# A change to a kernel

A Trainium2 kernel in Tile for eight cores. Each change is traced through the code before it is run; then its result is given, and at the end why.

## The inputs

From the reference program:

~~~python
kernel_name = 'mk_seq_preln_d1_jaxref_r8_7f64cf'
_drawn_inputs = setup_float32
def setup_float32(seed: int=0):
    np.random.seed(seed)
    _w = jnp.asarray
    def _L0_attn_setup():
        import jax, jax.numpy as jnp
        import numpy as np
        B, S, D, H = (2, 256, 256, 16)
        HD = D // H
        def _alibi_slopes(num_heads):
            ratio = 2.0 ** (-8.0 / num_heads)
            return ratio ** jnp.arange(1, num_heads + 1, dtype=jnp.float32)
        key = jax.random.key(0)
        ks = jax.random.split(key, 9)
        sd = 1.0 / np.sqrt(D)
        inp = {'x': jax.random.normal(ks[0], (B, S, D), dtype=jnp.float32)}
        for i, name in enumerate(['Wq', 'Wk', 'Wv', 'Wo']):
            inp[name] = jax.random.normal(ks[1 + i], (D, D), dtype=jnp.float32) * sd
        for i, name in enumerate(['bq', 'bk', 'bv', 'bo']):
            inp[name] = jax.random.normal(ks[5 + i], (D,), dtype=jnp.float32) * 0.02
        return inp
    _L0_attn_in = _L0_attn_setup()
    def _L0_ffn_setup():
        import jax, jax.numpy as jnp
        import numpy as np
        EPS = 1e-08
        def _quantize(w):
            gamma = jnp.mean(jnp.abs(w))
            return jnp.clip(jnp.round(w / (gamma + EPS)), -1.0, 1.0)
        def _bitlinear(x, w):
            return jnp.matmul(x, _quantize(w).T)
        key = jax.random.key(0)
        k1, k2, k3, k4 = jax.random.split(key, 4)
        d, h = (256, 704)
        x = jax.random.normal(k1, (4, 256, d), dtype=jnp.float32)
        w1 = jax.random.normal(k2, (h, d), dtype=jnp.float32)
        w2 = jax.random.normal(k3, (h, d), dtype=jnp.float32)
        w3 = jax.random.normal(k4, (d, h), dtype=jnp.float32)
        return {'x': x, 'w1': w1, 'w2': w2, 'w3': w3}
    _L0_ffn_in = _L0_ffn_setup()
    _d = {'L0_attn_x': _L0_attn_in['x'], 'L0_attn_Wq': _L0_attn_in['Wq'], 'L0_attn_bq': _L0_attn_in['bq'], 'L0_attn_Wk': _L0_attn_in['Wk'], 'L0_attn_bk': _L0_attn_in['bk'], 'L0_attn_Wv': _L0_attn_in['Wv'], 'L0_attn_bv': _L0_attn_in['bv'], 'L0_attn_Wo': _L0_attn_in['Wo'], 'L0_attn_bo': _L0_attn_in['bo'], 'L0_ffn_w1': _L0_ffn_in['w1'], 'L0_ffn_w2': _L0_ffn_in['w2'], 'L0_ffn_w3': _L0_ffn_in['w3']}
    _x0 = _d['L0_attn_x']
    _d['L0_attn_x'] = jax.random.normal(jax.random.fold_in(jax.random.key(0), 1), (1, 2048, 256), dtype=_x0.dtype)
    del _x0
    return _d
def setup_float32(seed=0):
    import zlib
    import numpy as np
    out = dict(_drawn_inputs(seed))
    spreads = {}
    factors = {'L0_attn_bq': 6.572, 'L0_attn_bk': 8.0}
    for name, (base, spread) in spreads.items():
        noise = np.random.default_rng([zlib.crc32(name.encode()), seed]).standard_normal(out[name].shape)
        drawn = base * np.exp(spread * noise) if base else spread * noise
        out[name] = jnp.asarray(drawn.astype(out[name].dtype))
    for name, factor in factors.items():
        out[name] = (out[name] * factor).astype(out[name].dtype)
    return out
def setup_inputs():
    return {k: jnp.asarray(v).astype(jnp.bfloat16) for k, v in setup_float32(0).items()}
~~~

## The kernel

This version passes the check below. Parts that the changes do not touch are left out, as marked.

~~~python
import contextlib
import numpy as np
import ml_dtypes
import concourse.bass as bass
from concourse import mybir
BF = mybir.dt.bfloat16
F32 = mybir.dt.float32
I32 = mybir.dt.int32
ALU = mybir.AluOpType
ACTF = mybir.ActivationFunctionType
AX = mybir.AxisListType
S, D, H, HD = 2048, 256, 16, 16
NCH, CH = 4, 512
FF = 704
CA = 224
NWARM = 26
FREE0 = {"PE": 17.1, "ACT": 17.8, "DVE": 18.6, "POOL": 19.1, "SP": 17.0}
TQ0 = 18.0
TX = 18.2
TWL = 22.6
TR5 = 19.4
SD, TD, AD = 0.54, 0.11, 0.31
PRN = (5.0, 11.0, 22.0, -50.0)
SHIFT = 40.0
GROUPS = [list(range(8))]
def input_shard_spec():
    return {}
def _split_bf16(v, n):
    out = []
    r = np.asarray(v, np.float64)
    for _ in range(n):
        a = r.astype(ml_dtypes.bfloat16)
        out.append(a)
        r = r - a.astype(np.float64)
    return out
def _tables():
# ... lines 37 to 42 left out
    for c in range(8):
        for h in range(2):
# ... lines 45 to 48 left out
            aug[c, 1, h, 17] = aug[c, 1, h, 19] = slo
            for k, part in enumerate(_split_bf16(-su * j - SHIFT, 3)):
                aug[c, 1, h, 20 + k] = part
    p = np.arange(128)
    tri = np.where(p[:, None] > p[None, :], -1e30, 0.0)
    return aug.reshape(8, 128, S), np.concatenate([np.eye(128), p[:, None] <= p[None, :], tri], 1).astype(ml_dtypes.bfloat16)
class _Task:
    __slots__ = ("eng", "dur", "deps", "fn", "prio", "alloc", "uses", "end", "idx")
class _Sched:
    LAT = 0.18
    PE_SCALE = 0.66
    FILL = 0.07
    def __init__(self, free, pools):
        self.free = dict(free)
        self.pools = {p: (n, []) for p, n in pools.items()}
        self.tasks = []
        self.users = {}
    def add(self, eng, dur, fn, deps=(), prio=0.0, alloc=(), uses=()):
        t = _Task()
        t.eng, t.dur, t.fn, t.prio = eng, dur * (self.PE_SCALE if eng == "PE" else 1.0), fn, prio
        t.deps = [d if isinstance(d, tuple) else (d, None) for d in deps]
        t.alloc, t.uses, t.end, t.idx = list(alloc), [a[1] for a in alloc] + list(uses), None, len(self.tasks)
        for u in t.uses:
            self.users.setdefault(u, []).append(t)
        self.tasks.append(t)
        return t
    def _ready(self, t):
        est = self.free[t.eng]
        for d, lat in t.deps:
            if isinstance(d, float):
# ... lines 79 to 82 left out
            if lat is None:
                lat = self.LAT if d.eng != t.eng else {"DVE": 0.1, "ACT": 0.14}.get(t.eng, 0.0)
            est = max(est, d.end + lat)
        need = {}
        for p, _ in t.alloc:
            need[p] = need.get(p, 0) + 1
        for p, k in need.items():
            n, hist = self.pools[p]
            for key in hist[:len(hist) - n + k] if len(hist) + k > n else ():
                for u in self.users[key]:
                    if u.end is None:
                        return None
                    est = max(est, u.end + (self.LAT if u.eng != t.eng else 0.0))
        return est
    def run(self, filler=None):
        left = list(self.tasks)
        log = []
        while left:
            best = {}
            for t in left:
                e = self._ready(t)
                if e is not None:
                    best.setdefault(t.eng, []).append((e, t))
            assert best, [x.idx for x in left][:20]
            eng = min(best, key=lambda k: min(e for e, _ in best[k]))
            lo = min(e for e, _ in best[eng])
            e, t = min(((e, t) for e, t in best[eng] if e <= lo + 0.12), key=lambda x: (x[1].prio, x[1].idx))
            if eng == "PE" and filler and not any(p == "cx" for p, _ in t.alloc):
                filler(int((e - self.free[eng] - 0.02) / self.FILL))
            t.end = e + t.dur
            self.free[eng] = t.end
            for p, key in t.alloc:
                self.pools[p][1].append(key)
# ... lines 116 to 119 left out
def _slope_rows():
    j = np.arange(S) - (S - 1.0)
    t = np.zeros((H, 3, S), ml_dtypes.bfloat16)
    for h in range(H):
        s = float(np.float32(2.0 ** (-8.0 / H)) ** np.float32(h + 1))
        for k, part in enumerate(_split_bf16(s * j, 3)):
            t[h, k] = part
    return t
def _layer_with_row_max(tc, ins, out, cst_d, srow_d):
    nc = tc.nc
    x = ins["L0_attn_x"][0]
    NT = S // 128
    with contextlib.ExitStack() as st:
        con = st.enter_context(tc.tile_pool(name="s_con", bufs=1))
        wk = st.enter_context(tc.tile_pool(name="s_wk", bufs=2))
        pbig = st.enter_context(tc.psum_pool(name="s_big", bufs=1))
        psm = st.enter_context(tc.psum_pool(name="s_sm", bufs=2))
        def ct(shape, dt, name):
            return con.tile(shape, dt, name=name)
        cst = ct([128, 256], BF, "s_cst")
        nc.sync.dma_start(out=cst[:, 0:128], in_=cst_d[:, 0:128])
        nc.sync.dma_start(out=cst[:, 128:256], in_=cst_d[:, 256:384])
        ident, tri = cst[:, 0:128], cst[:, 128:256]
        ones = ct([128, 128], BF, "s_ones")
# ... lines 144 to 150 left out
        def layernorm(src, dst):
            stt = wk.tile([128, 6], F32, name="s_stt")
            mv = wk.tile([128, 2], F32, name="s_mv")
            sd = wk.tile([128, 2], F32, name="s_sd")
            nc.vector.bn_stats(out=stt[:], in_=src)
            nc.vector.bn_aggr(out=mv[:], in_=stt[:])
            nc.scalar.activation(sd[:, 0:1], mv[:, 1:2], ACTF.Ln, bias=eps[:])
            nc.scalar.activation(sd[:, 1:2], sd[:, 0:1], ACTF.Exp, scale=-0.5)
            nc.vector.tensor_scalar(out=dst, in0=src, scalar1=mv[:, 0:1], scalar2=sd[:, 1:2], op0=ALU.subtract, op1=ALU.mult)
        def transposed(src, dst):
            tp = psm.tile([128, 2, 128], BF, name="s_tp", tag="s")
            for k in range(2):
                nc.tensor.transpose(tp[:, k], src[:, 128 * k:128 * k + 128], ident)
            nc.vector.tensor_copy(out=dst, in_=tp[:])
        for t in range(NT):
            xt = wk.tile([128, D], BF, name="s_x")
            nc.sync.dma_start(out=xt[:], in_=x[128 * t:128 * t + 128])
            xn = wk.tile([128, D], BF, name="s_xn")
            layernorm(xt[:], xn[:])
            transposed(xn, xnT[:, :, 128 * t:128 * t + 128])
        with tc.For_i(0, H) as h:
            w = wk.tile([128, 3, 2, 16], BF, name="s_w")
            b = wk.tile([1, 3, 16], BF, name="s_b")
            for i, n in enumerate("qkv"):
                nc.sync.dma_start(out=w[:, i], in_=ins["L0_attn_W" + n].rearrange("(k p) d -> p k d", k=2)[:, :, bass.ds(h * 16, 16)])
                nc.sync.dma_start(out=b[:, i], in_=ins["L0_attn_b" + n].rearrange("(o d) -> o d", o=1)[:, bass.ds(h * 16, 16)])
            sl = wk.tile([3, S], BF, name="s_sl")
            nc.sync.dma_start(out=sl[:], in_=srow_d[bass.ds(h, 1)].squeeze(0))
            for i, f in ((0, 0.25),):
                nc.vector.tensor_scalar(out=w[:, i], in0=w[:, i], scalar1=f, scalar2=None, op0=ALU.mult)
                nc.vector.tensor_scalar(out=b[:, i], in0=b[:, i], scalar1=f, scalar2=None, op0=ALU.mult)
            on = wk.tile([1, 512], BF, name="s_on")
            nc.vector.memset(on[:], 1.0)
            qk = wk.tile([16, 2, S], BF, name="s_qk")
            for i in range(2):
                for c in range(4):
                    p = psm.tile([16, 512], F32, name="s_p", tag="s")
# ... lines 188 to 191 left out
            v = wk.tile([128, NT, 17], BF, name="s_v")
            nc.vector.memset(v[:], 1.0)
            for t in range(NT):
                p = psm.tile([128, 16], F32, name="s_pv", tag="s")
# ... lines 196 to 199 left out
            for t in range(NT):
                n = 128 * (t + 1)
                sc = pbig.tile([128, S], F32, name="s_sc", tag="b")
# ... lines 203 to 208 left out
                mx = wk.tile([128, 2], F32, name="s_mx")
                nc.vector.tensor_reduce(out=mx[:, 0:1], in_=sc[:, 0:n], axis=AX.X, op=ALU.max)
                nc.vector.tensor_scalar(out=mx[:, 1:2], in0=mx[:, 0:1], scalar1=-1.0, scalar2=None, op0=ALU.mult)
                pr = wk.tile([128, S], BF, name="s_pr")
                nc.scalar.activation(pr[:, 0:n], sc[:, 0:n], ACTF.Exp, bias=mx[:, 1:2])
                pT = wk.tile([128, S], BF, name="s_pT")
                for a in range(0, t + 1, 4):
                    m = min(4, t + 1 - a)
                    tp = psm.tile([128, 512], BF, name="s_tq", tag="s")
# ... lines 218 to 220 left out
                cx = psm.tile([128, 17], F32, name="s_cx", tag="s")
                for kb in range(t + 1):
                    nc.tensor.matmul(cx[:], lhsT=pT[:, 128 * kb:128 * kb + 128], rhs=v[:, kb], start=(kb == 0), stop=(kb == t))
                rz = wk.tile([128, 1], F32, name="s_rz")
                nc.vector.reciprocal(out=rz[:], in_=cx[:, 16:17])
                nc.vector.tensor_scalar(out=ctx[:, t, bass.ds(h * 16, 16)], in0=cx[:, 0:16], scalar1=rz[:], scalar2=None, op0=ALU.mult)
        wst = ct([128, 2, D], BF, "s_wo")
        nc.sync.dma_start(out=wst[:], in_=ins["L0_attn_Wo"].rearrange("(k p) d -> p k d", k=2))
        bo = ct([1, D], BF, "s_bo")
        nc.sync.dma_start(out=bo[:], in_=ins["L0_attn_bo"].rearrange("(o d) -> o d", o=1))
        wT = ct([128, 2, 2, FF], BF, "s_wT")
        w3T = ct([128, 6, D], BF, "s_w3T")
        for i, n in enumerate(("w1", "w2", "w3")):
            P, A, B = (88, 8, D) if i < 2 else (128, 2, FF)
            wr = ct([P, A, B], BF, f"s_r{n}")
            nc.sync.dma_start(out=wr[:], in_=ins["L0_ffn_" + n].rearrange("(a p) d -> p a d", p=P))
            sm = ct([P, 2], F32, f"s_sm{n}")
            nc.vector.tensor_reduce(out=sm[:, 0:1], in_=wr[:], axis=AX.XY, op=ALU.add, apply_absolute_value=True)
            tot = psm.tile([128, 1], F32, name="s_tot", tag="s")
            nc.tensor.matmul(tot[:], lhsT=onesf[0:P, :], rhs=sm[:, 0:1], start=True, stop=True)
            th = ct([128, 2], F32, f"s_th{n}")
            nc.vector.tensor_scalar(out=th[:, 0:1], in0=tot[:], scalar1=1.0 / (FF * D), scalar2=1e-8, op0=ALU.mult, op1=ALU.add)
# ... lines 243 to 248 left out
            if i < 2:
                for a in range(8):
                    tp = psm.tile([128, 2, 88], BF, name="s_tw", tag="s")
# ... lines 252 to 254 left out
            else:
                for m in range(6):
                    pp = 128 if m < 5 else 64
                    tp = psm.tile([128, 2, 128], BF, name="s_t3", tag="s")
# ... lines 259 to 261 left out
        for t in range(NT):
            xt = wk.tile([128, D], BF, name="s_x")
            nc.sync.dma_start(out=xt[:], in_=x[128 * t:128 * t + 128])
            cT = wk.tile([128, 2, 128], BF, name="s_cT")
            transposed(ctx[:, t], cT[:])
            po = psm.tile([128, D], F32, name="s_po", tag="s")
# ... lines 268 to 270 left out
            y = wk.tile([128, D], F32, name="s_y")
            nc.vector.tensor_tensor(out=y[:], in0=po[:], in1=xt[:], op=ALU.add)
            xn = wk.tile([128, D], BF, name="s_xn")
            layernorm(y[:], xn[:])
            x2T = wk.tile([128, 2, 128], BF, name="s_x2T")
            transposed(xn, x2T[:])
            hd = wk.tile([128, 6, 128], BF, name="s_hd")
            for m in range(6):
                pp = 128 if m < 5 else 64
                f = psm.tile([128, 2, 128], F32, name="s_f", tag="s")
                for i in range(2):
                    for k in range(2):
                        nc.tensor.matmul(f[0:pp, i], lhsT=wT[:, k, i, 128 * m:128 * m + pp], rhs=x2T[:, k], start=(k == 0), stop=(k == 1))
                g = wk.tile([128, 128], F32, name="s_g")
                nc.scalar.activation(g[0:pp], f[0:pp, 0], ACTF.Tanh, scale=0.5)
                nc.vector.scalar_tensor_tensor(out=hd[0:pp, m], in0=g[0:pp], scalar=1.0, in1=f[0:pp, 1], op0=ALU.add, op1=ALU.mult)
            p2 = psm.tile([128, D], F32, name="s_p2", tag="s")
            for m in range(6):
                pp = 128 if m < 5 else 64
                nc.tensor.matmul(p2[:], lhsT=hd[0:pp, m], rhs=w3T[0:pp, m], start=(m == 0), stop=(m == 5))
            ob = wk.tile([128, D], BF, name="s_ob")
            nc.vector.scalar_tensor_tensor(out=ob[:], in0=p2[:], scalar=0.5, in1=y[:], op0=ALU.mult, op1=ALU.add)
            nc.sync.dma_start(out=out[128 * t:128 * t + 128, :], in_=ob[:])
def kernel(tc, ins, outs):
    nc = tc.nc
    x = ins["L0_attn_x"][0]
    out = outs[0][0]
    aug_np, cst_np = _tables()
    aug_d = nc.inline_tensor(aug_np, name="t_aug")
    cst_d = nc.inline_tensor(cst_np, name="t_cst")
    srow_d = nc.inline_tensor(_slope_rows(), name="t_srow")
    pid = nc.partition_id()
    def own(ap):
        return ap[bass.ds(pid, 1)].squeeze(0)
    keep = contextlib.ExitStack()
    flagp = keep.enter_context(tc.tile_pool(name="flagp", bufs=1))
    flag = flagp.tile([1, 1], I32, name="flag")
    with contextlib.ExitStack() as st:
        con = st.enter_context(tc.tile_pool(name="con", bufs=1))
        wk = st.enter_context(tc.tile_pool(name="wk", bufs=2))
        pP = st.enter_context(tc.tile_pool(name="pP", bufs=5))
        psc = st.enter_context(tc.psum_pool(name="psc", bufs=3))
        pctx = st.enter_context(tc.psum_pool(name="pctx", bufs=1))
        pm = st.enter_context(tc.psum_pool(name="pm", bufs=1))
        def ct(shape, dt, name):
            return con.tile(shape, dt, name=name)
        xg = [ct([128, 2, 512], BF, f"xg{c}") for c in range(2)]
        xg2 = ct([128, 2, 2, 512], BF, "xg2")
        gsum = ct([1, 8, 4], F32, "gsum")
        w12g = ct([128, 8, 2, 2, 88], BF, "w12g")
        w3g = ct([128, 8, 6, 32], BF, "w3g")
        gcnt = ct([1, 8, 4], F32, "gcnt")
        cA = ct([128, 2, 128], BF, "cA")
        cB = [ct([128, 2, 64], BF, f"cB{c}") for c in range(2)]
        oA = ct([128, 8, D], BF, "oA")
        oB = [ct([64, 8, D], BF, f"oB{c}") for c in range(2)]
        shared = [t[:] for t in [xg[1], xg2, gsum, w12g, w3g, gcnt, cA, oA] + cB + oB]
        st.enter_context(tc.manual_schedule())
        cc = st.enter_context(tc.collective(replica_groups=GROUPS, sems=12, shared_outs=shared))
        sem = dict(zip(("x1", "x2", "ws", "w", "c0", "c1", "c2", "c3", "oA", "oB0", "oB1", "g"), cc.sems))
        xo = [ct([128, D], BF, f"xo{a}") for a in range(2)]
        xown = own(x.rearrange("(c s p) d -> s c p d", s=8, p=64))
        xl = ct([128, 4, D], BF, "xl")
        wst = ct([128, 3, 2, 32], BF, "wst")
        wsrc = [own(ins[n].rearrange("(k p) (s e) -> s p k e", p=128, s=8)) for n in ("L0_attn_Wq", "L0_attn_Wk", "L0_attn_Wv")]
        cst = ct([128, 256], BF, "cst")
        ident = cst[:, 0:128]
        keep01 = cst[:, 128:256]
        bcb = ct([128, 1], BF, "bcb")
        nc.gpsimd.memset(bcb[:], 0.0)
        aug = [ct([128, CH], BF, f"aug{c}") for c in range(NCH)]
        asrc = own(aug_d)
        w12s = ct([128, 2, D], BF, "w12s")
        w3s = ct([32, FF], BF, "w3s")
        wo = ct([128, 2, D], BF, "wo")
        bvt = ct([128, 2], BF, "bvt")
        bo = ct([1, D], BF, "bo")
        xB = ct([64, 2, D], BF, "xB")
        def load_aug(c):
            nc.sync.dma_start(out=aug[c][:], in_=asrc[:, c * CH:(c + 1) * CH])
        for t, eng in ((0, nc.sync), (2, nc.scalar)):
            eng.dma_start(out=xl[:, t:t + 2], in_=x[128 * t:128 * t + 256].rearrange("(t p) d -> p t d", p=128))
        nc.sync.dma_start(out=xo[0][0:64], in_=xown[1])
        nc.scalar.preload_act_table_set("exp_and_others")
        nc.scalar.dma_start(out=cst[:], in_=cst_d[:, 0:256])
        nc.sync.dma_start(out=wst[:, 1], in_=wsrc[1])
        nc.sync.dma_start(out=wst[:, 0], in_=wsrc[0])
        load_aug(0)
        for q, n in enumerate(("L0_attn_bk", "L0_attn_bq")):
            src = own(ins[n].rearrange("(s h e o) -> s h e o", s=8, h=2, o=1))
            for h in range(2):
                (nc.sync if q else nc.scalar).dma_start(out=bcb[64 * q + 32 * h:64 * q + 32 * h + 16], in_=src[h])
        for c2 in range(2):
            nc.sync.dma_start(out=xo[1][64 * c2:64 * c2 + 64], in_=xown[2 + c2])
        nc.sync.dma_start(out=wst[:, 2], in_=wsrc[2])
        load_aug(1)
        mhalf = ct([128, 2], F32, "mhalf")
        nc.gpsimd.memset(mhalf[:], -0.5)
        wkq = ct([128, 2, 2, 2, 32], BF, "wkq")
        nc.gpsimd.memset(wkq[:], 0.0)
        bscl = ct([128, 1], F32, "bscl")
        nc.gpsimd.memset(bscl[0:64], 1.0)
        nc.gpsimd.memset(bscl[64:128], 0.25)
        vaug = [ct([128, 4, 2, 17], BF, f"vaug{c}") for c in range(NCH)]
        for c in range(NCH):
            nc.gpsimd.memset(vaug[c][:], 1.0)
# ... lines 377 to 382 left out
        KQ = [ct([128, CH], BF, f"KQ{c}") for c in range(NCH)]
        KR = [ct([128, CH], BF, f"KR{c}") for c in range(NCH)]
        QR = [ct([128, CH], BF, f"QR{c}") for c in range(NCH)]
# ... lines 386 to 388 left out
        stt = ct([128, 6, 6], F32, "stt")
        mv = ct([128, 6, 2], F32, "mv")
        rs = ct([128, 6, 2], F32, "rs")
        xnl = ct([128, 4, D], BF, "xnl")
        nmr = ct([128, 4], F32, "nmr")
        def stats(i, src):
            P = src.shape[0]
            nc.vector.bn_stats(out=stt[0:P, i], in_=src)
            nc.vector.bn_aggr(out=mv[0:P, i], in_=stt[0:P, i])
        def rstd(a, b):
            P = 64 if a == 4 else 128
            nc.vector.tensor_scalar(out=rs[0:P, a:b, 0], in0=mv[0:P, a:b, 1], scalar1=1e-5, scalar2=None, op0=ALU.add)
            nc.gpsimd.tensor_tensor(out=rs[0:P, a:b, 1], in0=rs[0:P, a:b, 0], in1=mhalf[0:P, 0:b - a], op=ALU.pow)
        def apply(eng, i, src, dst):
            P = dst.shape[0]
            eng.tensor_scalar(out=dst, in0=src, scalar1=mv[0:P, i, 0:1], scalar2=rs[0:P, i, 1:2], op0=ALU.subtract, op1=ALU.mult)
        def nm(a, b):
            nc.vector.scalar_tensor_tensor(out=nmr[:, a:b], in0=mv[:, a:b, 0], scalar=-1.0, in1=rs[:, a:b, 1], op0=ALU.mult, op1=ALU.mult)
        def act_apply(t):
            nc.scalar.activation(xnl[:, t], xl[:, t], ACTF.Identity, bias=nmr[:, t:t + 1], scale=rs[:, t, 1:2])
        pkA = psc.tile([128, CA], F32, name="pkA", tag="sc")
        pkB = pm.tile([128, CH - CA], F32, name="pkB", tag="m")
        def ln_first():
# ... lines 412 to 426 left out
            tps = [psc.tile([128, 512], BF, name=f"tpx{k}", tag="sc") for k in range(2)]
# ... lines 428 to 433 left out
            tp = pctx.tile([128, 2, 64], BF, name="tp", tag="cx")
# ... lines 435 to 440 left out
            cc.wait_inc(sem["x1"], 16, acquire=[xg[1][:]])
            for i, n in enumerate(("L0_ffn_w1", "L0_ffn_w2")):
                nc.gpsimd.dma_start(out=w12s[0:88, i], in_=own(ins[n].rearrange("(s p) d -> s p d", s=8)))
            nc.gpsimd.dma_start(out=w3s[:], in_=own(ins["L0_ffn_w3"].rearrange("(s p) f -> s p f", s=8)))
            for pk, a, b in ((pkA, 0, CA), (pkB, CA, CH)):
                nc.tensor.matmul(pk[:], lhsT=ident, rhs=aug[0][:, a:b], start=True, stop=False)
            nc.vector.tensor_tensor(out=bcol[:], in0=bcb[:], in1=bscl[:], op=ALU.mult)
            for k in range(2):
                for pk, a, b in ((pkA, 0, CA), (pkB, CA, CH)):
                    nc.tensor.matmul(pk[:], lhsT=wkq[:, k].rearrange("p a b c -> p (a b c)"), rhs=xnT(0, k)[:, a:b], start=False, stop=(k == 1))
            for dst, r in ((KQ[0], slice(0, 64)), (QR[0], slice(64, 128))):
                nc.scalar.activation(dst[0:64, 0:CA], pkA[r], ACTF.Identity, bias=bcol[r])
                nc.vector.tensor_scalar(out=dst[0:64, CA:CH], in0=pkB[r], scalar1=bcol[r], scalar2=None, op0=ALU.add)
            live["t"] = pctx.tile([128, 512], F32, name="warm2", tag="cx")
            junk(4)
            stats(5, xo[1][:])
            rstd(5, 6)
        def xnT(c, k):
            return xg[c][:, k] if c < 2 else xg2[:, c - 2, k]
        zz = ct([128, 512], BF, "zz")
        nc.vector.memset(zz[:], 0.0)
        live = {"t": pctx.tile([128, 512], F32, name="warm", tag="cx")}
        def junk(n, cols=256, first=True):
            for i in range(n):
                nc.tensor.matmul(live["t"][:, 256:256 + cols], lhsT=zz[:, 0:128], rhs=zz[:, 0:cols], start=first, stop=first, skip_group_check=True)
# ... lines 466 to 469 left out
        add = sch.add
        V, T, A, PO, SP = nc.vector, nc.tensor, nc.scalar, nc.gpsimd, nc.sync
        tl = {}
        def ps(key, pool, shape, dt, name):
            p, tag = pool_of[pool]
            tl[key] = p.tile(shape, dt, name=name, tag=tag)
            return tl[key]
        def later(f, *a, **k):
            return lambda: f(*a, **k)
        def send(deps, prio, dst, src, name, inc, **pat):
            def fn():
                for d_, s_ in zip(dst, src):
                    cc.remote_dma_broadcast_einops(d_, s_, remote_sem=sem[name], **pat)
                cc.wait_inc(sem[name], inc, acquire=acq)
            acq = [d_ for d_ in dst]
            return add("POOL", 0.3 * len(dst), fn, deps, prio)
        W = 2.1
        QK, VV, KD, KRT, QR1, KR1 = {}, {}, {}, [], [], []
        QK[0] = [TQ0]
        def wk2(k):
            return wkq[:, k].rearrange("p a b c -> p (a b c)")
        def proj1(dep, prio):
            def aug0():
                a_ = ps("p1a", "sc", [128, CA], F32, "p1a")
                T.matmul(a_[:], lhsT=ident, rhs=aug[1][:, 0:CA], start=True, stop=False)
            def mk(k):
                if k == 0:
                    ps("p1b", "m", [128, CH - CA], F32, "p1b")
                T.matmul(tl["p1a"][:], lhsT=wk2(k), rhs=xnT(1, k)[:, 0:CA], start=False, stop=(k == 1))
                T.matmul(tl["p1b"][:], lhsT=wk2(k), rhs=xnT(1, k)[:, CA:CH], start=(k == 0), stop=(k == 1))
            t0 = add("PE", 0.15, aug0, [dep], prio, alloc=[("sc", "p1a")])
            t1 = add("PE", 0.43, later(mk, 0), [t0, dep], prio, alloc=[("m", "p1b")], uses=["p1a"])
            t2 = add("PE", 0.43, later(mk, 1), [t1], prio, uses=["p1a", "p1b"])
            r = []
            for dst, rr in ((KQ[1], slice(0, 64)), (QR[1], slice(64, 128))):
                r.append(add("ACT", 0.3, lambda dst=dst, rr=rr: A.activation(dst[0:64, 0:CA], tl["p1a"][rr], ACTF.Identity, bias=bcol[rr]), [t2], prio, uses=["p1a"]))
                r.append(add("DVE", 0.46, lambda dst=dst, rr=rr: V.scalar_tensor_tensor(out=dst[0:64, CA:CH], in0=tl["p1b"][rr], scalar=bcol[rr], in1=aug[1][rr, CA:CH], op0=ALU.add, op1=ALU.add), [t2], prio, uses=["p1b"]))
            QK[1] = r
            for dst, src, q in ((QR[1], QR[1], QR1), (KR[1], KQ[1], KR1)):
                q.append((add("SP", 0.55, later(SP.dma_start, out=dst[64:128], in_=src[0:64]), r, prio + 0.5), 1.9))
        def proj(c, dep, prio):
            key = f"kq{c}"
            def mk(k):
                if k == 0:
                    ps(key, "m", [128, 512], F32, "psm")
                T.matmul(tl[key][:], lhsT=wk2(k), rhs=xnT(c, k), start=(k == 0), stop=(k == 1))
            t1 = add("PE", 0.43, later(mk, 0), [dep], prio, alloc=[("m", key)])
            t2 = add("PE", 0.43, later(mk, 1), [t1], prio, uses=[key])
            e = add("DVE", 0.66, lambda: V.scalar_tensor_tensor(out=KQ[c][:], in0=tl[key][:], scalar=bcol[:], in1=aug[c][:], op0=ALU.add, op1=ALU.add), [t2, LD[f"aug{c}"]], prio, uses=[key])
            r = []
            for dst, src in ((QR[c][0:64], KQ[c][64:128]), (QR[c][64:128], KQ[c][64:128]), (KR[c][64:128], KQ[c][0:64])):
                r.append((add("SP", 0.55, later(SP.dma_start, out=dst, in_=src), [e], prio), 1.9))
            QK[c], KD[c] = r[:2], [e, r[2]]
        def proj_v(c, deps, prio):
            key = f"v{c}"
            def mk():
                pv = ps(key, "m", [128, 4, 32], F32, "pv")
                for t in range(4):
                    for k in range(2):
                        T.matmul(pv[:, t], lhsT=xnT(c, k)[:, 128 * t:128 * t + 128], rhs=wst[:, 2, k], start=(k == 0), stop=(k == 1))
            t = add("PE", 0.25, mk, deps, prio, alloc=[("m", key)])
            VV[c] = add("DVE", 0.2, lambda: V.tensor_copy(out=vaug[c][:, :, :, 0:16], in_=tl[key][:].rearrange("p t (h e) -> p t h e", h=2)), [t], prio, uses=[key])
        glist = []
        for c in range(NCH):
# ... lines 534 to 537 left out
            gs = [banks[i:i + 2] for i in range(0, len(banks), 2)]
            for i, g in enumerate(gs):
                glist.append((c, g, i == 0, i == len(gs) - 1))
        G = len(glist)
# ... lines 542 to 545 left out
        def scores(gis):
# ... lines 547 to 549 left out
            for gi in gis:
                c, g, _, _ = glist[gi]
                sc, rep = tl["s", gi], gi - gis[0]
                for b, pieces in enumerate(g):
                    off = 0
                    for (h, kb, q0) in pieces:
# ... lines 556 to 561 left out
        def mask(gi, off):
            p = tl["p", gi][:, :, off:off + 128]
            V.tensor_tensor(out=p, in0=p, in1=keep01.unsqueeze(1).broadcast_to([128, 2, 128]), op=ALU.mult)
        def width(gi):
            return sum(512 - q0 for (_, _, q0) in glist[gi][1][0])
        def expo(gi):
            w = width(gi)
            pt = tl["p", gi] = pP.tile([128, 2, 512], BF, name="pt")
            A.activation(pt[:, :, 0:w], tl["s", gi][:, :, 0:w], ACTF.Exp)
        def av(gi):
# ... lines 572 to 575 left out
            cx = tl["cx", c]
            for b, pieces in enumerate(g):
                off = 0
                for (h, kb, q0) in pieces:
# ... lines 580 to 585 left out
        def attention(c):
# ... lines 587 to 593 left out
            for gp in gps:
                deps = list(QK[c][:1] if c > 1 and len(gp) == 1 else QK[c])
                for i, gi in enumerate(gp):
                    for q in {kb // 4 for pieces in glist[gi][1] for (_, kb, _) in pieces}:
                        deps += KD[q][:1] if q > 1 else QK[q]
# ... lines 599 to 618 left out
        def normalise(c, dep, gi):
# ... lines 620 to 625 left out
                dep = add("DVE", 0.21, lambda: V.tensor_copy(out=cs[:], in_=tl["cx", c][:, :, :, 0:17]), [dep], gi - 3.0, uses=[("cx", c)])
            else:
                u = [("cx", c)]
            def src():
                return cs if cs is not None else tl["cx", c]
            t1 = add("DVE", 0.12, lambda: V.reciprocal(out=rz, in_=src()[:, :, :, 16:17]), [dep], pr, uses=u)
            t2 = add("DVE", 0.2, lambda: V.tensor_tensor(out=cn[:], in0=src()[:, :, :, 0:16], in1=rz.broadcast_to([128, 4, 2, 16]), op=ALU.mult), [t1], pr, uses=u)
            key = f"ct{c}"
            pool = "m" if c < NCH - 1 else "sc"
            def tr():
                tp = ps(key, pool, [32, 512], BF, "tpc")
                for t in range(4):
                    T.transpose(tp[:, t * 128:(t + 1) * 128], cn[:, t].rearrange("p h e -> p (h e)"), ident)
            t3 = add("PE", 0.4, tr, [t2], pr, alloc=[(pool, key)])
            t4 = add("DVE", 0.33, lambda: V.tensor_copy(out=cT[c][:], in_=tl[key][:]), [t3], pr, uses=[key])
            dst = cA[:, :, 64 * (1 - c):64 * (2 - c)] if c < 2 else cB[c - 2][:]
            def fn():
                for h in range(2):
                    cc.remote_dma_broadcast_einops(dst[:, h], cT[c][16 * h:16 * h + 16], remote_sem=sem[f"c{c}"], rearrange="R p (S f) -> S (R p) f")
                cc.wait_inc(sem[f"c{c}"], 32, acquire=[dst])
            CTX[c] = (add("POOL", 0.6, fn, [t4], pr), W if c < NCH - 1 else 1.4)
            CTX[c, "rz"], CTX[c, "tr"], CTX[c, "ev"] = t1, t3, t4
        wth = ct([128, 8], F32, "wth")
# ... lines 649 to 661 left out
        WG = {}
        def ffn_weights():
            sums, wl = [], [TWL]
            for d_, s_, du in ((wa12[:], w12s[0:88].rearrange("p i d -> p (i d)"), 0.2), (wa3[:], w3s[:], 0.25)):
                sums.append(add("DVE", du, later(V.tensor_scalar, out=d_.bitcast(I16), in0=s_.bitcast(I16), scalar1=0x7FFF, scalar2=None, op0=ALU.bitwise_and), wl, 4.0))
            def s1():
                pa = ps("pa", "m", [128, 4], F32, "pa")
                for i in range(2):
                    for k in range(2):
                        T.matmul(pa[:, i:i + 1], lhsT=wa12[:, i * D + 128 * k:i * D + 128 * k + 128], rhs=ones[0:88, 0:1], start=(k == 0), stop=(k == 1), skip_group_check=True)
                for m in range(6):
                    n = 128 if m < 5 else 64
                    T.matmul(pa[0:n, 2:3], lhsT=wa3[:, 128 * m:128 * m + n], rhs=ones[0:32, 0:1], start=(m == 0), stop=(m == 5), skip_group_check=True)
            t = add("PE", 0.4, s1, sums, 3.5, alloc=[("m", "pa")])
            t = add("DVE", 0.07, lambda: V.tensor_copy(out=wab[:, 0:3], in_=tl["pa"][:, 0:3]), [t], 3.5, uses=["pa"])
            t = add("PE", 0.1, lambda: T.matmul(ps("p1", "m", [1, 4], F32, "ps1")[:], lhsT=onesf[:, 0:1], rhs=wab[:], start=True, stop=True), [t], 5.0, alloc=[("m", "p1")])
            ws = ct([1, 4], F32, "ws")
            t = add("DVE", 0.07, lambda: V.tensor_copy(out=ws[:], in_=tl["p1"][:]), [t], 5.0, uses=["p1"])
            t = send([t], 5.0, [gsum[:]], [ws[:]], "ws", 16, repeat="R p f -> S p R f")
            t = add("DVE", 0.1, lambda: V.tensor_reduce(out=gsr[:], in_=gsum[:].rearrange("p r f -> p f r"), axis=AX.X, op=ALU.add), [(t, W)], 8.0)
            t = add("PE", 0.1, lambda: T.matmul(ps("p2", "m", [128, 4], F32, "ps2")[:], lhsT=onesf[0:1, :], rhs=gsr[:], start=True, stop=True), [t], 8.0, alloc=[("m", "p2")])
            t = add("DVE", 0.07, lambda: V.tensor_scalar(out=wth[:, 0:3], in0=tl["p2"][:, 0:3], scalar1=1.0 / (FF * D), scalar2=1e-8, op0=ALU.mult, op1=ALU.add), [t], 8.0, uses=["p2"])
            t0 = add("DVE", 0.07, lambda: V.tensor_scalar(out=wth[:, 3:6], in0=wth[:, 0:3], scalar1=-0.5, scalar2=None, op0=ALU.mult), [t], 8.0)
            t = add("DVE", 0.07, lambda: V.tensor_scalar(out=wth[:, 0:3], in0=wth[:, 0:3], scalar1=0.5, scalar2=None, op0=ALU.mult), [t0], 8.0)
            q = []
            for i, s_, t_, d_, P, da, db in ((2, w3s[:], tmp3[:], w3r[:], 32, 0.31, 0.86), (0, w12s[0:88, 0], tmp[:, 0], w12q[:, 0], 88, 0.2, 0.4), (1, w12s[0:88, 1], tmp[:, 1], w12q[:, 1], 88, 0.2, 0.4)):
                u = add("DVE", da, later(V.tensor_scalar, out=t_, in0=s_, scalar1=wth[0:P, 3 + i:4 + i], scalar2=None, op0=ALU.is_lt), [t], 9.0)
                q.append(add("DVE", db, later(V.scalar_tensor_tensor, out=d_, in0=s_, scalar=wth[0:P, i:i + 1], in1=t_, op0=ALU.is_gt, op1=ALU.subtract), [u], 9.0))
            pm_ = []
            for a, b, m in ((0, 80, 5), (80, 88, 1)):
                dv = w3q[:, 8 * a:8 * b].rearrange("p (m r e) -> p r m e", m=m, r=8)
                pm_.append(add("POOL", 0.7 if m == 5 else 0.13, later(PO.tensor_copy, out=dv, in_=w3r[:].rearrange("p (r h) -> p r h", r=8)[:, :, a:b].rearrange("p r (m e) -> p r m e", m=m)), [q[0]], 9.0))
            def tr():
                tp = ps("tpw", "m", [128, 2, 2, 88], BF, "tpw")
                for k in range(2):
                    for i in range(2):
                        T.transpose(tp[:, k, i], w12q[:, i, k * 128:(k + 1) * 128], ident[0:88, 0:88])
            t = add("PE", 0.3, tr, q[1:], 11.0, alloc=[("m", "tpw")])
            o1 = add("DVE", 0.25, lambda: V.tensor_copy(out=w12o[:], in_=tl["tpw"][:]), [t], 11.0, uses=["tpw"])
            def tr3():
                tp = ps("tpv", "m", [128, 6, 32], BF, "tpv")
                for m in range(6):
                    n = 16 if m < 5 else 8
                    T.transpose(tp[0:8 * n, m], w3q[:, 128 * m:128 * m + 8 * n], ident[0:32, 0:32])
            def ev3():
                V.tensor_copy(out=w3o[:, 0:5], in_=tl["tpv"][:, 0:5])
                V.tensor_copy(out=w3o[0:64, 5], in_=tl["tpv"][0:64, 5])
            t = add("PE", 0.25, tr3, pm_, 12.0, alloc=[("m", "tpv")])
            o2 = add("DVE", 0.25, ev3, [t], 12.0, uses=["tpv"])
            def snd():
                cc.remote_dma_broadcast_einops(w12g[:].rearrange("p s k i h -> p s (k i h)"), w12o[:].rearrange("p k i h -> p (k i h)"), remote_sem=sem["w"], repeat="R p f -> S p R f")
                cc.remote_dma_broadcast_einops(w3g[:].rearrange("p s m d -> p s (m d)"), w3o[:].rearrange("p m d -> p (m d)"), remote_sem=sem["w"], repeat="R p f -> S p R f")
                cc.wait_inc(sem["w"], 32, acquire=[w12g[:], w3g[:]])
            t = add("POOL", 0.6, snd, [o1, o2], 12.0)
            loc = []
            for i in range(2):
                for k in range(2):
                    loc.append(add("POOL", 0.76, later(PO.tensor_copy, out=w12T[:, k, i, 0:640].rearrange("p (m r e) -> p r m e", m=5, r=8), in_=w12g[:, :, k, i, 0:80].rearrange("p r (m e) -> p r m e", m=5)), [(t, W + 0.5)], 17.0))
                    loc.append(add("POOL", 0.1, later(PO.tensor_copy, out=w12T[:, k, i, 640:704].rearrange("p (r e) -> p r e", r=8), in_=w12g[:, :, k, i, 80:88]), [(t, W + 0.5)], 17.0))
            WG["T"], WG["g"] = loc, (t, W + 0.5)
        xbA = ct([128, D], F32, "xbA")
        xbB = ct([64, 2, D], F32, "xbB")
        XB, BVB = [], []
# ... lines 725 to 728 left out
            b = [add("DVE", 0.16, later(V.tensor_scalar, out=bvb[:, h], in0=ones[:], scalar1=bvt[:, h:h + 1], scalar2=None, op0=ALU.mult), [LD[f"bv{h}"]], pr) for h in range(2)]
            def mk(h):
                if h == 0:
                    ps("pbb", "m", [128, D], F32, "pbb")
                T.matmul(tl["pbb"][:], lhsT=(bvb[:, 0], bvb[:, 1], ones[0:1, :])[h], rhs=(wo[:, 0], wo[:, 1], bo[:])[h], start=(h == 0), stop=(h == 2))
            for h in range(3):
                t = add("PE", 0.22, later(mk, h), b + [LD["wo0"], LD["wo1"], LD["bo"]] if h == 0 else [t], pr, alloc=[("m", "pbb")] if h == 0 else (), uses=["pbb"])
            XB.append(add("DVE", 0.34, lambda: V.tensor_tensor(out=xbA[:], in0=xo[0][:], in1=tl["pbb"][:], op=ALU.add), [t, LD["xo"]], pr, uses=["pbb"]))
            for c in range(2):
                XB.append(add("DVE", 0.34, lambda c=c: V.tensor_tensor(out=xbB[:, c], in0=xB[:, c], in1=tl["pbb"][0:64], op=ALU.add), [t, LD[f"xB{c}"]], pr, uses=["pbb"]))
            h1 = add("DVE", 0.2, later(V.tensor_copy, out=xhl[0:64], in_=xbB[:, 1]), XB[-1:], pr + 5)
            BVB.append(add("DVE", 0.34, later(V.tensor_tensor, out=xhl[64:128], in0=xbB[:, 1], in1=xhl[0:64], op=ALU.subtract), [h1], pr + 5))
            BVB.append(add("DVE", 0.08, later(V.tensor_copy, out=ii[0:64], in_=ident[0:64, 0:64]), [0.0], pr + 5))
            BVB.append(add("DVE", 0.08, later(V.tensor_copy, out=ii[64:128], in_=ident[64:128, 64:128]), [0.0], pr + 5))
        def ffn(P, cl, ctx, xb, oall, osem, stores, prs, pl, tail=False, after=None):
            nm = osem
            f32 = P / 128
            y = ct([P, D], F32, "y" + nm)
            stt = ct([P, 6], F32, "st" + nm)
            mv = ct([P, 2], F32, "mv" + nm)
            sm = ct([P, 2], F32, "sm" + nm)
            xn2 = ct([P, D], BF, "xn2" + nm)
            x2T = ct([128, 2, P], BF, "x2T" + nm)
            th = ct([128, 6, P], F32, "th" + nm)
            hd = ct([128, 6, P], BF, "hd" + nm)
            ob = ct([P, D], BF, "ob" + nm)
            pr = iter(prs)
            p = next(pr)
            def k(x):
                return x + nm
            def wo_(h):
                if h == 0:
                    ps(k("po"), pl[0], [P, D], F32, "po")
                T.matmul(tl[k("po")][:], lhsT=cl[:, h], rhs=wo[:, h], start=(h == 0), stop=(h == 1))
            if not tail:
                t = add("PE", 0.22, later(wo_, 0), ctx + XB, p, alloc=[(pl[0], k("po"))])
                t = add("PE", 0.22, later(wo_, 1), [t], p, uses=[k("po")])
                ty = add("DVE", 0.34, lambda: V.tensor_tensor(out=y[:], in0=tl[k("po")][:], in1=xb, op=ALU.add), [t], p, uses=[k("po")])
                y_ = lambda: y[:]
                yu = []
            else:
                def pre():
                    po = ps(k("po"), pl[0], [P, D], F32, "po")
                    T.matmul(po[:], lhsT=ii[:], rhs=xhl[:], start=True, stop=False)
                def wot(h):
                    T.matmul(tl[k("po")][:], lhsT=cl[:, h], rhs=wo[:, h], start=False, stop=(h == 1))
                t = add("PE", 0.22, pre, BVB + [CTX[3, "rz"]], p + 10, alloc=[(pl[0], k("po"))])
                for h in range(2):
                    ty = t = add("PE", 0.15, later(wot, h), [t] + ctx, p, uses=[k("po")])
                CTX["wo"] = t
                y_ = lambda: tl[k("po")][:]
                yu = [k("po")]
            t = add("DVE", 0.34, lambda: V.bn_stats(out=stt[:], in_=y_()), [ty], p, uses=yu)
            t = add("DVE", 0.07, later(V.bn_aggr, out=mv[:], in_=stt[:]), [t], p)
            ta = t = add("DVE", 0.07, later(V.tensor_scalar, out=sm[:, 0:1], in0=mv[:, 1:2], scalar1=1e-5, scalar2=None, op0=ALU.add), [t], p)
            t = add("POOL", 0.45, later(PO.tensor_tensor, out=sm[:, 1:2], in0=sm[:, 0:1], in1=mhalf[0:P, 0:1], op=ALU.pow), [t], p - 20)
            if tail:
                tc_ = add("DVE", 0.36, lambda: V.tensor_scalar(out=xn2[:], in0=y_(), scalar1=mv[:, 0:1], scalar2=None, op0=ALU.subtract), [ta], p, uses=yu)
                dg = ct([P, P], BF, "dg")
                t = add("DVE", 0.12, later(V.tensor_scalar, out=dg[:], in0=ident[0:P, 0:P], scalar1=sm[:, 1:2], scalar2=None, op0=ALU.mult), [t, tc_], p)
            else:
                t = add("DVE", 0.32, lambda: V.tensor_scalar(out=xn2[:], in0=y_(), scalar1=mv[:, 0:1], scalar2=sm[:, 1:2], op0=ALU.subtract, op1=ALU.mult), [t], p, uses=yu)
            ycp = [add("ACT", 0.45, lambda: A.activation(y[:], tl[k("po")][:], ACTF.Identity), [t], p, uses=yu)] if tail else []
            p = next(pr)
            def tr():
                tp = ps(k("t2"), pl[1], [128, 2, P], F32 if tail else BF, "tp2")
                for kk in range(2):
                    if tail:
                        T.matmul(tp[:, kk], lhsT=xn2[:, kk * 128:(kk + 1) * 128], rhs=dg[:], start=True, stop=True)
                        continue
                    T.transpose(tp[:, kk], xn2[:, kk * 128:(kk + 1) * 128], ident[0:P, 0:P])
            t = add("PE", 0.22 * f32, tr, [t], p, alloc=[(pl[1], k("t2"))])
            tx = add("DVE", 0.2, lambda: V.tensor_copy(out=x2T[:], in_=tl[k("t2")][:]), [t], p, uses=[k("t2")])
            def parts(ms):
                full = [m for m in ms if m < 5]
                r = [(128, slice(full[0], full[-1] + 1), slice(0, len(full)))]
                if 5 in ms:
                    r.append((64, slice(5, 6), slice(len(full), len(full) + 1)))
                return r
            hds, ths = [], {}
            halves = ((0, 1, 2), (3, 4, 5))
            if tail:
                steps = [(ms, i) for i in range(2) for ms in halves]
                THS = {ms: ct([128, 3, P], F32, f"th{nm}{ms[0]}") for ms in halves}
                HDS = {ms: ct([128, 3, P], BF, f"hd{nm}{ms[0]}") for ms in halves}
                th_ = lambda pp, ms, a: THS[ms][0:pp, slice(a.start - ms[0], a.stop - ms[0])]
                hd_ = lambda pp, ms, a: HDS[ms][0:pp, slice(a.start - ms[0], a.stop - ms[0])]
            else:
                steps = [(ms, i) for ms in (halves if P == 128 else (tuple(range(6)),)) for i in range(2)]
                th_ = lambda pp, ms, a: th[0:pp, a]
                hd_ = lambda pp, ms, a: hd[0:pp, a]
            if True:
                for ms, i in steps:
                    p = prs[-1] if tail else next(pr)
                    key = k(f"f{i}{ms[0]}")
                    pool = pl[2 + i] if not tail else "m" if i and ms[0] else "sc"
                    def mm(j, i=i, ms=ms, key=key, pool=pool):
                        m = ms[j]
                        if j == 0:
                            ps(key, pool, [128, len(ms), P], F32, "f")
                        n = 16 if m < 5 else 8
                        for kk in range(2):
                            T.matmul(tl[key][0:8 * n, j], lhsT=w12T[:, kk, i, 128 * m:128 * m + 8 * n], rhs=x2T[:, kk], start=(kk == 0), stop=(kk == 1))
                    for j in range(len(ms)):
                        t = add("PE", 0.22 * f32, later(mm, j), [tx] + WG["T"][4 * i:4 * i + 4] + ([CTX[after, "tr"]] if after and i else []) if j == 0 else [t], p, alloc=[(pool, key)] if j == 0 else (), uses=[] if j == 0 else [key])
                    if i == 0:
                        def tanh(ms=ms, key=key):
                            for (pp, a, b) in parts(ms):
                                A.activation(th_(pp, ms, a), tl[key][0:pp, b], ACTF.Tanh, scale=0.5)
                        ths[ms] = add("ACT", 0.4, tanh, [t], p - 20, uses=[key])
                    else:
                        def gate(ms=ms, key=key):
                            for (pp, a, b) in parts(ms):
                                V.scalar_tensor_tensor(out=hd_(pp, ms, a), in0=th_(pp, ms, a), scalar=1.0, in1=tl[key][0:pp, b], op0=ALU.add, op1=ALU.mult)
                        hds.append(add("DVE", 0.5, gate, [t, ths[ms]] + ([CTX[after, "ev"]] if after else []), p, uses=[key]))
            p = next(pr)
            def o_(m):
                if m == 0:
                    ps(k("p2"), pl[4], [P, D], F32, "p2")
                pp = 128 if m < 5 else 64
                T.matmul(tl[k("p2")][:], lhsT=hd_(pp, halves[m // 3], slice(m, m + 1)).squeeze(1), rhs=w3g[0:pp, :, m], start=(m == 0), stop=(m == 5))
            for m in range(6):
                t = add("PE", 0.22, later(o_, m), (hds[:1] if tail else hds) + [WG["g"]] if m == 0 else [t] + (hds[1:] if tail and m == 3 else []), p, alloc=[(pl[4], k("p2"))] if m == 0 else (), uses=[] if m == 0 else [k("p2")])
            t = add("DVE", 0.34, lambda: V.scalar_tensor_tensor(out=ob[:], in0=tl[k("p2")][:], scalar=0.5, in1=y[:], op0=ALU.mult, op1=ALU.add), [t] + ycp, p, uses=[k("p2")])
            t = send([t], p, [oall[:]], [ob[:]], osem, 16, repeat="R p f -> S p R f")
            if tail:
                for q, (e, eng) in enumerate((("SP", SP), ("ACT", A))):
                    add(e, 0.4, later(eng.dma_start, out=out[3 * CH:, :].rearrange("(r q p) d -> q p r d", r=8, q=2)[q], in_=oall[32 * q:32 * q + 32]), [(t, W)], 100.0)
                return
            for c, a in stores:
                add("SP", 0.4, later(SP.dma_start, out=out[c * CH:(c + 1) * CH, :].rearrange("(r p) d -> p r d", r=8), in_=oall[a:a + 64]), [(t, W)], 100.0)
        gok = ct([128, 2, 8 * NCH], F32, "gok")
        gsm = ct([128, 4], F32, "gsm")
        gout = ct([1, 4], F32, "gout")
        gt = ct([1, 1], F32, "gt")
        nc.gpsimd.memset(gsm[:], 0.0)
        def keep_warm(n, dep, key):
            def go(first):
                if first:
                    ps(key, "sc", [128, 256], F32, "jk")
                T.matmul(tl[key][:], lhsT=zz[:, 0:128], rhs=zz[:, 0:256], start=True, stop=True)
            t = dep
            for i in range(n):
                t = add("PE", 0.21, later(go, i == 0), [t], 900.0, alloc=[("sc", key)] if i == 0 else (), uses=[] if i == 0 else [key])
        def guard(pr):
            rzf = rzall[:].rearrange("p c t h o -> p (c t h o)")
            t = add("DVE", 0.08, later(V.tensor_scalar, out=gok[:, 0], in0=rzf, scalar1=1e-30, scalar2=None, op0=ALU.is_ge), [CTX[c, "rz"] for c in range(NCH)], pr)
            t = add("DVE", 0.08, later(V.scalar_tensor_tensor, out=gok[:, 1], in0=rzf, scalar=1e30, in1=gok[:, 0], op0=ALU.is_le, op1=ALU.mult), [t], pr)
            t = add("DVE", 0.08, later(V.tensor_reduce, out=gsm[:, 0:1], in_=gok[:, 1], axis=AX.X, op=ALU.add), [t], pr)
            t = add("PE", 0.1, lambda: T.matmul(ps("psg", "sc", [1, 4], F32, "psg")[:], lhsT=onesf[:, 0:1], rhs=gsm[:], start=True, stop=True), [t], pr, alloc=[("sc", "psg")])
            t = add("DVE", 0.08, lambda: V.tensor_copy(out=gout[:], in_=tl["psg"][:]), [t], pr, uses=["psg"])
            t = send([t], pr, [gcnt[:]], [gout[:]], "g", 16, repeat="R p f -> S p R f")
            t = add("DVE", 0.08, lambda: V.tensor_reduce(out=gt[:], in_=gcnt[:, :, 0], axis=AX.X, op=ALU.add), [(t, W)], pr)
            add("DVE", 0.08, later(V.tensor_scalar, out=flag[:], in0=gt[:], scalar1=float(8 * 128 * 8 * NCH), scalar2=None, op0=ALU.is_lt), [t], pr)
        wosrc = ins["L0_attn_Wo"].rearrange("(r h e) d -> h r e d", r=8, h=2)
        bvsrc = ins["L0_attn_bv"].rearrange("(r h e o) -> h r e o", r=8, h=2, o=1)
        def x2tr():
            tp = ps("xs1", "sc", [128, 2, 128], BF, "tp1")
            for k in range(2):
                T.transpose(tp[:, k], xnt[1][:, k * 128:(k + 1) * 128], ident)
        t = add("DVE", 0.27, later(apply, V, 5, xo[1][:], xnt[1][:]), [TR5], -2.2)
        t = add("PE", 0.2, x2tr, [t], -2.2, alloc=[("sc", "xs1")])
        X2E = add("DVE", 0.2, lambda: V.tensor_copy(out=xnTo[1][:].rearrange("p c k r -> p k c r"), in_=tl["xs1"][:].rearrange("p k (c r) -> p k c r", c=2)), [t], -1.4, uses=["xs1"])
        TX2 = (send([X2E], -2.2, [xg2[:].rearrange("p c k r -> p (c k) r")], [xnTo[1][:].rearrange("p c k r -> p (c k) r")], "x2", 16, repeat="R p k f -> S p k (R f)"), W)
        proj_v(0, [TQ0], 0.5)
        proj1(TX, -1.5)
        LD = {}
        for key, fn in (("wo0", later(SP.dma_start, out=wo[:, 0], in_=wosrc[0])), ("wo1", later(SP.dma_start, out=wo[:, 1], in_=wosrc[1])),
                        ("bv0", later(SP.dma_start, out=bvt[:, 0:1], in_=bvsrc[0])), ("bv1", later(SP.dma_start, out=bvt[:, 1:2], in_=bvsrc[1])),
                        ("bo", later(SP.dma_start, out=bo[:], in_=ins["L0_attn_bo"].rearrange("(o d) -> o d", o=1))),
                        ("aug2", later(load_aug, 2)), ("aug3", later(load_aug, 3)),
                        ("xo", later(SP.dma_start, out=xo[0][64:128], in_=xown[0])),
                        ("xB0", later(SP.dma_start, out=xB[:, 0], in_=xown[2])), ("xB1", later(SP.dma_start, out=xB[:, 1], in_=xown[3]))):
            LD[key] = (add("SP", 0.55, fn, [0.0], 1.0 + 0.01 * len(LD)), 2.0)
        ffn_weights()
        proj_v(1, [TX], 4.0)
        proj(2, TX2, -0.5)
        proj_v(2, [TX2], 9.5)
        resid(12.0)
        proj(3, TX2, 9.0)
        proj_v(3, [TX2], 17.0)
        KRT.append((add("SP", 0.55, later(SP.dma_start, out=KR[0][64:128], in_=KQ[0][0:64]), list(QK[0]), 0.0), 1.9))
        for c in range(NCH):
            attention(c)
        ffn(128, cA, [CTX[0], CTX[1]], xbA[:], oA, "oA", ((1, 0), (0, 64)), (16.0, 18.0, 20.0, 21.0, 22.0, 23.0, 25.0), ("m", "m", "m", "m", "m"))
        ffn(64, cB[0], [CTX[2]], xbB[:, 0], oB[0], "oB0", ((2, 0),), (24.0, 26.0, 200.0, 201.0, 202.0), ("m", "m", "m", "m", "m"), after=3)
        ffn(64, cB[1], [CTX[3]], None, oB[1], "oB1", ((3, 0),), (-50.0,) * 5, ("cx", "m", "sc", "sc", "cx"), True)
        guard(-10.0)
        keep_warm(8, CTX[3, "tr"], "jkA")
        keep_warm(13, CTX["wo"], "jkB")
        def filler(n):
            if live["t"] is not None:
                junk(min(n, 30), 128, not live.get("c"))
        sch.run(filler)
    bad = nc.values_load(flag[:], min_val=0, max_val=1)
    with tc.If(bad == 1):
        _layer_with_row_max(tc, ins, out, cst_d, srow_d)
    keep.close()
~~~

## The check

Each version is built for the chip and then run in the instruction-level simulator with its race detector on. The run must end, and the outputs must be finite and agree with the reference within bounds. A version can fail by a data race, a semaphore race, a deadlock, NaN or inf, wrong values, a read of memory that it has not written, or a refusal by the build. The simulator fills memory that was never written with NaN and refuses most reads of bytes that still belong to an earlier tile. Tile gives a tile its slot at its first write; tiles of one tag take their slots in the order in which the code first writes them, while other ready work may be reordered; a deadlock over slots is found when the kernel is built.

## Change 1, to the kernel above

~~~diff
--- before.py
+++ after.py
@@ -780,8 +780,8 @@
                 yu = [k("po")]
             t = add("DVE", 0.34, lambda: V.bn_stats(out=stt[:], in_=y_()), [ty], p, uses=yu)
             t = add("DVE", 0.07, later(V.bn_aggr, out=mv[:], in_=stt[:]), [t], p)
-            ta = t = add("DVE", 0.07, later(V.tensor_scalar, out=sm[:, 0:1], in0=mv[:, 1:2], scalar1=1e-5, scalar2=None, op0=ALU.add), [t], p)
-            t = add("POOL", 0.45, later(PO.tensor_tensor, out=sm[:, 1:2], in0=sm[:, 0:1], in1=mhalf[0:P, 0:1], op=ALU.pow), [t], p - 20)
+            ta = t
+            t = add("POOL", 0.45, later(PO.tensor_scalar, out=sm[:, 1:2], in0=mv[:, 1:2], scalar1=1e-5, scalar2=-0.5, op0=ALU.add, op1=ALU.pow), [t], p - 20)
             if tail:
                 tc_ = add("DVE", 0.36, lambda: V.tensor_scalar(out=xn2[:], in0=y_(), scalar1=mv[:, 0:1], scalar2=None, op0=ALU.subtract), [ta], p, uses=yu)
                 dg = ct([P, P], BF, "dg")
~~~

### Trace

1. The diff has one hunk, inside `ffn`. Removed: the DVE task writing `sm[:, 0:1]` as `mv[:, 1:2] + 1e-5`, and the POOL task `PO.tensor_tensor(... in1=mhalf[0:P, 0:1], op=ALU.pow)`. Added: `ta = t`, now naming the `bn_aggr` task, and one POOL task `PO.tensor_scalar(out=sm[:, 1:2], in0=mv[:, 1:2], scalar1=1e-5, scalar2=-0.5, op0=ALU.add, op1=ALU.pow)`. Buffers: `mv` [P, 2] F32, `sm` [P, 2] F32, both in SBUF, per call. No PSUM bank, semaphore count, tag or DMA changes.

2. Who writes what the new instruction reads? `later(V.bn_aggr, out=mv[:], in_=stt[:])` writes both columns of `mv`. The new task has deps `[t]` with `t` being that `bn_aggr`, so its code is emitted after it. The read is DVE to POOL; before, the crossing was from the DVE add. Tile derives the wait from the access to `mv`, so the Python dependency only sets emission order. The bytes are written, under the same name, before the read.

3. Does something still read `sm[:, 0:1]`, now never written? The printed readers are `scalar2=sm[:, 1:2]` in the non-tail `xn2` and `scalar1=sm[:, 1:2]` in `dg`. Both take column 1, which the POOL task writes for all P partitions. `sm` is created in `ffn` and no other printed line of `ffn` names it, nor is any of `ffn` left out. Column 0 stays unwritten and unread.

4. Values: (var + 1e-5) to the power -0.5. With op0 applied to in0 and scalar1, then op1 with scalar2, the result is the same as the earlier pair of instructions, where `nc.gpsimd.memset(mhalf[:], -0.5)` supplied the exponent. The same operand order is used by `apply`, which subtracts the mean and then multiplies. Variance is non-negative, so the base is at least 1e-5 and no NaN arises.

5. Is the operand form legal on POOL? `apply(eng, ...)` calls `eng.tensor_scalar` with two ops, though its printed call passes V. The kernel already runs `ALU.pow` on POOL as `tensor_tensor`. Immediates 1e-5 and -0.5 are fp32. All operands are SBUF, so the rule that GPSIMD cannot touch PSUM is kept. The Trainium skill does not say whether `pow` is accepted as the second op of a GpSimd `tensor_scalar`; no printed line refuses it. This remains a residual uncertainty rather than a finding.

6. Does the tail lose an ordering through `ta`? `tc_` now depends on `bn_aggr` and reads `mv[:, 0:1]` as a pointer scalar and the PSUM `po`. The removed DVE add stood between `bn_aggr` and `tc_`. Per the Trainium skill's VectorE page, a [P,1] value read by the very next DVE op without a semaphore is stale on silicon. Here the kernel is under `tc.manual_schedule()`; does that switch off Tile's waits? The compute chain prints no waits at all: `bn_stats` followed by `bn_aggr`, and `bn_aggr` followed by the old add reading `mv[:, 1:2]`, had this same adjacent DVE shape with `LAT` only a model. So waits come from access tracking, which covers `mv[:, 0:1]` likewise. The read is ordered.

7. Non-tail `xn2` on DVE reads `mv[:, 0:1]` and `sm[:, 1:2]`. Its dep is the POOL task, which itself follows `bn_aggr`. `dg` has `[t, tc_]`, so the POOL write precedes it. Both POOL and DVE only read `mv`, and no later write to `mv` exists in that call: `mv` is a `ct` tile of a bufs=1 pool with name `"mv" + nm`, distinct for oA, oB0 and oB1.

8. Can the changed timings turn the schedule into a deadlock? Removing a 0.07 DVE task shifts ends; `run` orders ready tasks and asserts when none is ready. Slot allocation goes through `alloc` keys: po, t2, f, p2 are unchanged, and their users unchanged. The pool tags with one buffer (`m`, `cx`) could be interleaved differently if an allocation order flips. `_ready` requires all earlier users of a slot to be finished, and returns `None` otherwise. A cross wait would need one task holding `m` while depending on a later holder of `m`. The candidate is oB0's `CTX[after, "tr"]`, whose `ct3` sits in `sc`, so it needs no `m`. oB1 priorities stay at -50, POOL at -70. Parts of `run` and `attention` are left out.

9. Emission order against remote sends: POOL `wait_inc` calls sit on the same queue as the new task. Its duration stays 0.45 and its priority `p - 20`, with an earlier start by about 0.07. All cores run one schedule, so counts 16 and 32 are untouched.

10. Weighing: no certain fault appears. The riskiest new access is POOL's read of `mv[:, 1:2]` straight after `bn_aggr`; the dependency `[t]` and Tile's tracking of `mv` close it. Remaining doubts are the fused add and pow on GpSimd and a reordered slot sequence. The forecast is a pass.

Verdict before the run: it passes the check (chance of passing: 85 in 100).

### Result

The version was refused by the build.

~~~text
AssertionError: tensor_scalar on nc.gpsimd: op0=add and op1=pow must each be one of bypass, add, subtract, mult, max, min, is_equal, is_gt, is_ge, is_le, is_lt, the Pool engine's TENSOR_SCALAR op set (neuron-cc: NCC_IXCG966 "Instruction engine check failed (Pool)"; a bit-vector op pair is a Vector-engine-only form there, NCC_IBIR766). not_equal and the bit-vector ops run on nc.vector.tensor_scalar; divide, pow, mod and abs_max on neither engine's tensor_scalar
~~~

## Trying a fix

The build refuses `tensor_scalar` on `nc.gpsimd` with op0=add and op1=pow: each op must come from Pool's list, which has `add` but not `pow`. The line at fault is the change's new POOL task in `ffn`, `PO.tensor_scalar(..., op0=ALU.add, op1=ALU.pow)`. Step 5 left this form as a doubt. The message adds that neither engine's `tensor_scalar` takes `pow`, so moving the fused instruction to `V` would not help. The removed line ran `pow` as a Pool `tensor_tensor` with `mhalf`, as `rstd` still does. A repair can supply a legal `pow` with a base of variance plus 1e-5 and still keep the add off DVE. Two Pool instructions in one task do so: `tensor_scalar` with only `add` into `sm[:, 0:1]`, then the `tensor_tensor` `pow`. `ta = t` stays.

~~~diff
--- before.py
+++ after.py
@@ -782,5 +782,8 @@
             t = add("DVE", 0.07, later(V.bn_aggr, out=mv[:], in_=stt[:]), [t], p)
             ta = t
-            t = add("POOL", 0.45, later(PO.tensor_scalar, out=sm[:, 1:2], in0=mv[:, 1:2], scalar1=1e-5, scalar2=-0.5, op0=ALU.add, op1=ALU.pow), [t], p - 20)
+            def inv_std():
+                PO.tensor_scalar(out=sm[:, 0:1], in0=mv[:, 1:2], scalar1=1e-5, scalar2=None, op0=ALU.add)
+                PO.tensor_tensor(out=sm[:, 1:2], in0=sm[:, 0:1], in1=mhalf[0:P, 0:1], op=ALU.pow)
+            t = add("POOL", 0.6, inv_std, [t], p - 20)
             if tail:
                 tc_ = add("DVE", 0.36, lambda: V.tensor_scalar(out=xn2[:], in0=y_(), scalar1=mv[:, 0:1], scalar2=None, op0=ALU.subtract), [ta], p, uses=yu)
~~~

`add` is in the list that the message prints, and the `pow` form is the one that built before, so the refusal should go. The values match the original pair. `sm[:, 0:1]` is written before the next Pool instruction reads it, and Tile tracks that access. No tile, bank or semaphore count is added. The remaining risk is the emission order: a missing DVE task and a modelled duration of 0.6 may reorder work over the single-slot PSUM tags. That risk is small. Chance of passing: 89 in 100.

The patched version passed the check.

The run confirms that the build accepts `tensor_scalar` with only `add` on Pool, then `tensor_tensor` with `pow`, and that the outputs pass; the patched version was not run on a chip. The patch cures the fault for the check. It keeps the add off DVE and gives up the single fused instruction, so `ffn` goes on using `mhalf` and `sm[:, 0:1]`. The order risk named in the forecast did not show; calling it small rested partly on lines of `run` and `attention` that are left out here.

## Why change 1 failed

The deciding rule comes from the build's message: an instruction has its own op set on each engine, and `pow` is outside the set of `tensor_scalar` on Pool and on the Vector engine alike. The message names only the instruction, the engine and the two ops, so operand values, waits and slots play no part.

Before the change these lines were protected by their form. Each `pow`, in `rstd` and in `ffn`, was a Pool `tensor_tensor` with a single `op`, and a separate DVE instruction added the 1e-5 beforehand.

On a chip. The build refuses this version, so no program exists and nothing reaches a chip.

The trace in hindsight. Step 5 went wrong. It reached the right question and dropped it: "no printed line refuses it. This remains a residual uncertainty rather than a finding." Acceptance of `pow` in `tensor_tensor` was allowed to weigh for `tensor_scalar`, although the two are different instructions. The `apply` line cited there shows only subtract and mult, both on the list.

The printed code held a strong hint. `rstd` adds with `nc.vector.tensor_scalar`, then raises to a power with `nc.gpsimd.tensor_tensor`, and a tile `mhalf` is filled with -0.5 only to supply a constant exponent. A `pow` with a scalar operand would have made that tile needless, which suggests that the short form was not available. The hint does not give the op list itself.

Step 6 inferred that the waits come from access tracking because none are printed; no line shows it, but the first kernel passed the race detector with the same unprinted waits.

Step 9 also erred, without effect on the result. It put the `wait_inc` calls on the Pool queue, but by default `cc.wait_inc` only declares a coming count: it executes nothing and holds no engine, and this core's later accesses to the `acquire` buffers wait. Its earlier start of about 0.07 is also too small: `_ready` adds 0.1 between two dependent DVE tasks, so without other delays the modelled Pool task starts 0.17 earlier.

Steps 2 and 3 hold, and the patched version rests on the same point as step 2: `mv` is written by `bn_aggr` before Pool reads it.

To carry over. When a change puts an op into another instruction or onto another engine, check it against the op set of that instruction on that engine; an op accepted in `tensor_tensor` on the same engine, as `pow` was here, proves nothing for `tensor_scalar`.
